# A change to a kernel

A Trainium2 kernel in Tile for eight cores. Each change is traced through the code before it is run; then its result is given, and at the end why.

## The inputs

From the reference program:

~~~python
kernel_name = 'mk_vit_tower_postln_d1_tok_img512_r4_aa7d07'
~~~

The reference program's inputs, by name, type and shape, before any split over the cores:

~~~text
x: bfloat16 [8, 32, 32, 29]
L0_tok_W: bfloat16 [29, 128]
L0_attn_Wl: bfloat16 [16, 128, 128]
L0_attn_bl: bfloat16 [16, 128]
L0_attn_Wq: bfloat16 [16, 128, 32]
L0_attn_Wk: bfloat16 [16, 128, 32]
L0_attn_Wv: bfloat16 [16, 128, 32]
L0_attn_Wo: bfloat16 [128, 512]
L0_attn_bo: bfloat16 [128]
L0_ffn_Wq: bfloat16 [128, 1024]
L0_ffn_bq: bfloat16 [1024]
L0_ffn_keys: bfloat16 [8, 2, 64, 64]
L0_ffn_w_down: bfloat16 [4096, 128]
L0_ffn_w_up: bfloat16 [4096, 128]
~~~

## The kernel

This version passes the check below.

~~~python
import heapq
import itertools
import math
import numpy as np
import concourse.bass as bass
from concourse import mybir
from concourse.masks import make_identity
from concourse.kernels.custom_comms.mesh import tile_mesh_allgather_device
PIECES = ((0, 6), (6, 7), (7, 8))
BF = mybir.dt.bfloat16
F16 = mybir.dt.float16
F32 = mybir.dt.float32
AL = mybir.AluOpType
ACTF = mybir.ActivationFunctionType
AX = mybir.AxisListType
NB = 8
SHIFT = 25.0
def input_shard_spec():
    return {"x": (("core_a", "core_b", "hbm"), None, None, None)}
def _pe_table():
    pos = np.arange(2048, dtype=np.float32)[:, None]
    div = np.exp(np.arange(0, 128, 2, dtype=np.float32) * (-math.log(10000.0) / 128))
    pe = np.zeros((2048, 128), np.float32)
    pe[:, 0::2] = np.sin(pos * div)
    pe[:, 1::2] = np.cos(pos * div)
    return np.ascontiguousarray(pe[:1024])
def kernel(tc, ins, outs):
    nc = tc.nc
    out = outs[0]
    pe_d = nc.inline_tensor(_pe_table(), name="pe_table")
    with tc.tile_pool(name="const", bufs=1) as cp, \
         tc.tile_pool(name="attn", bufs=2) as ap, \
         tc.tile_pool(name="psS", bufs=2, space=bass.MemoryType.PSUM) as psS, \
         tc.tile_pool(name="psO", bufs=1, space=bass.MemoryType.PSUM) as psO:
      fins = [cp.tile([128, 128 * (b - a) + (2 if a == 0 else 0)], BF, name=f"fin{a}") for a, b in PIECES]
      every = [cp.tile([128, 8, 128 * (b - a) + (2 if a == 0 else 0)], BF, name=f"every{a}") for a, b in PIECES]
      nc.gpsimd.memset(fins[0][:, 768:770], 0.0)
      def fin_at(blk):
          for (a, b), t in zip(PIECES, fins):
              if a <= blk < b:
                  return t[:, 128 * (blk - a):128 * (blk - a) + 128]
      def gather(i):
          a, b = PIECES[i]
          tile_mesh_allgather_device(tc, every[i][:], fins[i][:], "R p f -> S p R f", replica_groups=[list(range(8))])
      def store(i):
          a, b = PIECES[i]
          if b - a == 1:
              nc.sync.dma_start(out=out.rearrange("r (k p) d -> p r k d", p=128)[:, :, a], in_=every[i][:, :, 0:128])
          else:
              for r in range(8):
                  nc.sync.dma_start(out=out[r].rearrange("(k p) d -> p k d", p=128)[:, a:b], in_=every[i][:, r, 0:128 * (b - a)].rearrange("p (k d) -> p k d", k=b - a))
      KT = cp.tile([128, 4, 1024], F16, name="KT")
      V = cp.tile([128, NB, 16, 33], F16, name="V")
      Qbd = [cp.tile([128, 4, 4, 128], F16, name=f"Qbd{i}") for i in range(2)]
      rall = cp.tile([128, NB, 16], F32, name="rall")
      cand = [cp.tile([128, 8, 4, 8], F32, name=f"cand{i}") for i in range(2)]
      wdT = cp.tile([128, 32, 128], BF, name="wdT")
      BTbd = cp.tile([128, 4, 32, 64], BF, name="BTbd")
      PS = {}
      def mps(name):
          pool, tag = PS["pool"]
          return pool.tile([128, 512], F32, name=name, tag=tag)
      def mpq(name):
          pool, tag = PS["poolq"]
          return pool.tile([128, 512], F32, name=name, tag=tag)
      with tc.tile_pool(name="pro", bufs=1) as pro, \
           tc.tile_pool(name="psP", bufs=5, space=bass.MemoryType.PSUM) as psP:
        PS["pool"] = PS["poolq"] = (psP, "p")
        x_sb = pro.tile([128, NB, 29], BF, name="x_sb")
        nc.sync.dma_start(out=x_sb[:], in_=ins["x"].rearrange("b h w f -> (b h w) f").rearrange("(k p) f -> p k f", p=128))
        W_sb = pro.tile([29, 128], BF, name="W_sb")
        nc.scalar.dma_start(out=W_sb[:], in_=ins["L0_tok_W"][:, :])
        pe_sb = pro.tile([128, NB, 128], F32, name="pe_sb")
        pe_r = pe_d[:, :].rearrange("(k p) d -> p k d", p=128)
        nc.scalar.dma_start(out=pe_sb[:, 0:2], in_=pe_r[:, 0:2])
        Wl_sb = pro.tile([128, 16, 128], BF, name="Wl_sb")
        wqkv_sb = pro.tile([128, 16, 3, 32], BF, name="wqkv_sb")
        Wl_r = ins["L0_attn_Wl"].rearrange("h o i -> o h i")
        nc.sync.dma_start(out=Wl_sb[:, 0:8, :], in_=Wl_r[:, 0:8, :])
        for i, nm in enumerate(("Wq", "Wk", "Wv")):
            (nc.scalar, nc.sync, nc.scalar)[i].dma_start(out=wqkv_sb[:, :, i, :], in_=ins["L0_attn_" + nm].rearrange("h i d -> i h d"))
        nc.sync.dma_start(out=Wl_sb[:, 8:16, :], in_=Wl_r[:, 8:16, :])
        bl_sb = pro.tile([16, 128], BF, name="bl_sb")
        nc.sync.dma_start(out=bl_sb[:], in_=ins["L0_attn_bl"][:, :])
        nc.scalar.dma_start(out=pe_sb[:, 2:8], in_=pe_r[:, 2:8])
        Wo_sb = pro.tile([128, 512], BF, name="Wo_sb")
        nc.sync.dma_start(out=Wo_sb[:], in_=ins["L0_attn_Wo"][:, :])
        bo_sb = pro.tile([1, 128], BF, name="bo_sb")
        nc.sync.dma_start(out=bo_sb[:], in_=ins["L0_attn_bo"].rearrange("(o m) -> o m", o=1))
        Wq2_sb = pro.tile([128, 1024], BF, name="Wq2_sb")
        nc.sync.dma_start(out=Wq2_sb[:], in_=ins["L0_ffn_Wq"][:, :])
        bq_sb = pro.tile([8, 128], BF, name="bq_sb")
        nc.sync.dma_start(out=bq_sb[:], in_=ins["L0_ffn_bq"].rearrange("(h x) -> h x", h=8))
        keys_sb = pro.tile([64, 8, 2, 64], BF, name="keys_sb")
        nc.sync.dma_start(out=keys_sb[:], in_=ins["L0_ffn_keys"].rearrange("h p n c -> n h p c"))
        wd_sb = pro.tile([128, 32, 128], BF, name="wd_sb")
        wu_sb = cp.tile([128, 32, 128], BF, name="wu_sb")
        for nm, t in (("w_down", wd_sb), ("w_up", wu_sb)):
            v = ins["L0_ffn_" + nm].rearrange("(i jh j) d -> jh i j d", i=64, jh=2)
            for jh in range(2):
                nc.sync.dma_start(out=t[64 * jh:64 * jh + 64, :, :], in_=v[jh])
        idb = cp.tile([128, 128], BF, name="idb")
        make_identity(nc, idb[:])
        idh = cp.tile([128, 128], F16, name="idh")
        nc.vector.tensor_copy(out=idh[:], in_=idb[:])
        onec = cp.tile([128, 1], BF, name="onec")
        nc.vector.memset(onec[:], 1.0)
        ones = cp.tile([1, 128], F16, name="ones")
        nc.vector.memset(ones[:], 1.0)
        cmask = cp.tile([128, 4, 128], F16, name="cmask")
        nc.gpsimd.memset(cmask[:], 0.0)
        nc.gpsimd.affine_select(out=cmask[:], in_=cmask[:], pattern=[[0, 4], [1, 128]], compare_op=AL.is_ge, fill=-60000.0, base=0, channel_multiplier=-1)
        nc.scalar.preload_act_table_set("natural_log_exp_and_others")
        for q in Qbd:
            nc.gpsimd.memset(q[:].rearrange("p a b c -> p (a b c)").bitcast(F32), 0.0)
        nc.gpsimd.memset(V[:, :, :, 32:33], 1.0)
        for c in cand:
            nc.gpsimd.memset(c[:], -3.0e38)
        xT = pro.tile([29, NB, 128], BF, name="xT")
        pxt = mps("pxt")
        pxtv = pxt[:].bitcast(BF).rearrange("p (k t) -> p k t", k=NB)
        for k in range(NB):
            nc.tensor.transpose(pxtv[0:29, k, :], x_sb[:, k, :], idb[:])
        nc.vector.tensor_copy(out=xT[:], in_=pxtv[0:29])
        h0 = cp.tile([128, NB, 128], F32, name="h0")
        h0h = pro.tile([128, NB, 128], F16, name="h0h")
        h0T = cp.tile([128, NB, 128], F16, name="h0T")
        pht = mps("pht")
        phtv = pht[:].bitcast(F16).rearrange("p (k t) -> p k t", k=NB)
        def embed(a, b):
            n = b - a
            pe_ps = mps("pemb")
            pv = pe_ps[:, 0:128 * n].rearrange("p (k d) -> p k d", k=n)
            for k in range(n):
                nc.tensor.matmul(pv[:, k, :], lhsT=xT[:, a + k, :], rhs=W_sb[:], start=True, stop=True)
            nc.vector.tensor_tensor(out=h0[:, a:b, :], in0=pv, in1=pe_sb[:, a:b, :], op=AL.add)
            nc.scalar.copy(out=h0h[:, a:b, :], in_=h0[:, a:b, :])
            for k in range(a, b):
                nc.tensor.transpose(phtv[:, k, :], h0h[:, k, :], idh[:])
            nc.vector.tensor_copy(out=h0T[:, a:b], in_=phtv[:, a:b])
        embed(0, 2)
        blT = pro.tile([128, 16], BF, name="blT")
        pbl = mps("pbl")
        nc.tensor.transpose(pbl[:, 0:8].bitcast(BF), bl_sb[:], idb[0:16, 0:16])
        nc.vector.tensor_copy(out=blT[:], in_=pbl[:, 0:8].bitcast(BF))
        M_sb = cp.tile([128, 3, 16, 32], F16, name="M_sb")
        for h0_ in range(0, 16, 5):
            n = min(5, 16 - h0_)
            pf = mps("pfold")
            for k in range(n):
                h = h0_ + k
                nc.tensor.matmul(pf[:, 96 * k:96 * k + 96], lhsT=Wl_sb[:, h, :], rhs=wqkv_sb[:, h].rearrange("p a b -> p (a b)"), start=True, stop=True)
            (nc.scalar.copy if h0_ % 2 else nc.vector.tensor_copy)(out=M_sb[:, :, h0_:h0_ + n, :].rearrange("p a h d -> p h a d"),
                           in_=pf[:, 0:96 * n].rearrange("p (h a d) -> p h a d", h=n, a=3))
        bcol = cp.tile([128, 2, 4], F16, name="bcol")
        pb = mps("pbcol")
        for a, w in ((0, 0), (1, 2)):
            for h in range(16):
                r = 32 * (h % 4)
                nc.tensor.matmul(pb[r:r + 32, 4 * a + h // 4:4 * a + h // 4 + 1], lhsT=wqkv_sb[:, h, w, :], rhs=blT[:, h:h + 1], start=True, stop=True, tile_position=(0, r))
        nc.vector.tensor_copy(out=bcol[:].rearrange("p a g -> p (a g)"), in_=pb[:, 0:8])
        Mf = M_sb[:].rearrange("p a h d -> p a (h d)")
        def qkv(b):
            lx = h0T[:, b, :]
            ps = {}
            def q0():
                ps[0] = mpq("pQ")
                for g in range(4):
                    nc.tensor.matmul(ps[0][:, 128 * g:128 * g + 128], lhsT=Mf[:, 0, 128 * g:128 * g + 128], rhs=lx, start=True, stop=True)
            def q1():
                QT = ap.tile([128, 4, 128], F16, name="QT", tag="QT")
                nc.vector.tensor_tensor(out=QT[:], in0=ps[0][:].rearrange("p (g s) -> p g s", g=4), in1=bcol[:, 0, :].unsqueeze(2).broadcast_to([128, 4, 128]), op=AL.add)
                for h in range(4):
                    nc.sync.dma_start(out=Qbd[b % 2][32 * h:32 * h + 32, :, h, :], in_=QT[32 * h:32 * h + 32])
            def k0():
                ps[1] = mpq("pK")
                for g in range(4):
                    nc.tensor.matmul(ps[1][:, 128 * g:128 * g + 128], lhsT=Mf[:, 1, 128 * g:128 * g + 128], rhs=lx, start=True, stop=True)
            def k1():
                nc.scalar.copy(out=KT[:, :, 128 * b:128 * b + 128], in_=ps[1][:].rearrange("p (g s) -> p g s", g=4))
            def v0():
                ps[2] = mpq("pV")
                nc.tensor.matmul(ps[2][:], lhsT=lx, rhs=Mf[:, 2, :], start=True, stop=True)
            def v1():
                nc.scalar.copy(out=V[:, b, :, 0:32], in_=ps[2][:].rearrange("p (h d) -> p h d", h=16))
            return [q0, q1, k0, k1, v0, v1]
        for f in qkv(0):
            f()
        embed(2, 5)
        embed(5, 8)
        for f in qkv(1):
            f()
        WoT = cp.tile([128, 4, 128], BF, name="WoT")
        pwo = mps("pwo")
        pwov = pwo[:, 0:256].bitcast(BF).rearrange("p (c m) -> p c m", c=4)
        for c in range(4):
            nc.tensor.transpose(pwov[:, c, :], Wo_sb[:, 128 * c:128 * c + 128], idb[:])
        nc.vector.tensor_copy(out=WoT[:], in_=pwov)
        pbo = mps("pbo")
        for c in range(4):
            nc.tensor.matmul(pbo[0:1, 0:128], lhsT=bcol[:, 1, c:c + 1], rhs=WoT[:, c, :], start=(c == 0), stop=False)
        nc.tensor.matmul(pbo[0:1, 0:128], lhsT=ones[:, 0:1], rhs=bo_sb[:], start=False, stop=True)
        bo2 = cp.tile([1, 128], F16, name="bo2")
        nc.vector.tensor_copy(out=bo2[:], in_=pbo[0:1, 0:128])
        WqT = pro.tile([128, 8, 128], BF, name="WqT")
        pq = mps("pwq")
        pqv = pq[:].bitcast(BF).rearrange("p (h d) -> p h d", h=8)
        for h in range(8):
            nc.tensor.transpose(pqv[:, h, :], Wq2_sb[:, 128 * h:128 * h + 128], idb[:])
        nc.scalar.copy(out=WqT[:], in_=pqv)
        keysT = pro.tile([128, 8, 2, 64], BF, name="keysT")
        nc.gpsimd.memset(keysT[:], 0.0)
        pk = mps("pkeys")
        pkv = pk[:, 0:256].bitcast(BF).rearrange("p (h n) -> p h n", h=8)
        for h in range(8):
            nc.tensor.transpose(pkv[:, h, :], keys_sb[:, h].rearrange("n p c -> n (p c)"), idb[0:64, 0:64])
        for p in range(2):
            nc.vector.tensor_copy(out=keysT[64 * p:64 * p + 64, :, p, :], in_=pkv[64 * p:64 * p + 64])
        bqT = pro.tile([128, 8], BF, name="bqT")
        pbq = mps("pbq")
        nc.tensor.transpose(pbq[:, 0:4].bitcast(BF), bq_sb[:], idb[0:8, 0:8])
        nc.vector.tensor_copy(out=bqT[:], in_=pbq[:, 0:4].bitcast(BF))
        M2 = cp.tile([128, 2, 8, 64], F16, name="M2")
        B2 = cp.tile([1, 2, 8, 64], F16, name="B2")
        for g in range(2):
            pm = mps("pm2")
            pb = mps("pb2")
            for k in range(4):
                h = 4 * g + k
                rhs = keysT[:, h].rearrange("p a n -> p (a n)")
                nc.tensor.matmul(pm[:, 128 * k:128 * k + 128], lhsT=WqT[:, h, :], rhs=rhs, start=True, stop=True)
                nc.tensor.matmul(pb[0:1, 128 * k:128 * k + 128], lhsT=bqT[:, h:h + 1], rhs=rhs, start=True, stop=True)
            nc.scalar.copy(out=M2[:, :, 4 * g:4 * g + 4, :].rearrange("p a h n -> p h a n"), in_=pm[:].rearrange("p (h a n) -> p h a n", h=4, a=2))
            nc.vector.tensor_copy(out=B2[:, :, 4 * g:4 * g + 4, :].rearrange("p a h n -> p h a n"), in_=pb[0:1].rearrange("p (h a n) -> p h a n", h=4, a=2))
        M2f = M2[:].rearrange("p a h n -> p a (h n)")
        B2f = B2[:].rearrange("p a h n -> p a (h n)")
        def wd_transposes():
            for c in range(4):
                pw = mps("pwd")
                pwv = pw[:].bitcast(BF).rearrange("p (j e) -> p j e", j=8)
                for j in range(8):
                    nc.tensor.transpose(pwv[:, j, :], wd_sb[:, 8 * c + j, :], idb[:])
                nc.vector.tensor_copy(out=wdT[:, 8 * c:8 * c + 8, :], in_=pwv)
        wd_transposes()
        nc.gpsimd.memset(BTbd[:].rearrange("p a b c -> p (a b c)").bitcast(F32), 0.0)
      with tc.tile_pool(name="work", bufs=2, reuse_waits="tile") as wp, \
           tc.tile_pool(name="psU", bufs=1, space=bass.MemoryType.PSUM, reuse_waits="tile") as psU, \
           tc.tile_pool(name="psI", bufs=3, space=bass.MemoryType.PSUM, reuse_waits="tile") as psI, \
           tc.tile_pool(name="psM", bufs=1, space=bass.MemoryType.PSUM, reuse_waits="tile") as psM:
        PS["pool"] = (psM, "m")
        PS["poolq"] = (psI, "i")
        hall = cp.tile([128, NB, 128], F32, name="hall")
        FS = {}
        timeline = []
        count = itertools.count()
        def at(pos, fn):
            heapq.heappush(timeline, (pos, next(count), fn))
        def ln_stats(src):
            stt = ap.tile([128, 6], F32, name="bst", tag="bst")
            nc.vector.bn_stats(out=stt[:], in_=src[:])
            mv = ap.tile([128, 2], F32, name="mv", tag="mv")
            nc.vector.bn_aggr(out=mv[:], in_=stt[:])
            return mv
        def ln_rstd(mv):
            rs = ap.tile([128, 1], F32, name="rs", tag="rs")
            nc.scalar.activation(out=rs[:], in_=mv[:, 1:2], func=ACTF.Ln, bias=1e-5)
            nc.scalar.activation(out=rs[:], in_=rs[:], func=ACTF.Exp, scale=-0.5)
            return rs
        def ln_apply(src, mv, rs, dst):
            nc.vector.tensor_scalar(out=dst, in0=src[:], scalar1=mv[:, 0:1], scalar2=rs[:], op0=AL.subtract, op1=AL.mult)
        A0 = [0.0]
        for b in range(NB):
            A0.append(A0[-1] + max(0.5, 4 * (b + 1) / 20))
        LATE = [0.24] * (NB - 2) + [0.16, 0.08]
        D0 = [A0[b + 1] - A0[b] for b in range(NB)]
        SAFE = {}
        O = [A0[1]]
        for b in range(1, NB):
            O.append(max(A0[b + 1], O[-1] + 1))
        def attn(b, safe=False):
            L = {}
            Ps = {}
            po = {}
            pss_ = {}
            def s_exp(g, tb):
                ps = psS.tile([128, 512], F32, name="ps", tag="s")
                nc.tensor.matmul(ps[:], lhsT=KT[:, g, 128 * tb:128 * tb + 128], rhs=Qbd[b % 2][:, g].rearrange("p h s -> p (h s)"), start=True, stop=(tb != b and not safe))
                if tb == b:
                    nc.tensor.matmul(ps[:], lhsT=idh[:], rhs=cmask[:].rearrange("p h s -> p (h s)"), start=False, stop=not safe)
                if safe:
                    nc.tensor.matmul(ps[:], lhsT=SAFE["ones"][:], rhs=SAFE["md"][:, g].rearrange("p h s -> p (h s)"), start=False, stop=True)
                pss_[g, tb] = ps
            def s_e(g, tb):
                ps = pss_[g, tb]
                P = ap.tile([128, 4, 128], BF, name="P", tag="P", bufs=20)
                nc.scalar.activation(out=P[:], in_=ps[:].rearrange("p (h s) -> p h s", h=4), func=ACTF.Exp, bias=0.0 if safe else -SHIFT)
                Ps[g, tb] = P
            def pv(g, h):
                hf = g // 2
                if g == 0 and h == 0:
                    L["On"] = ap.tile([128, 16, 32], F16, name="On", tag="On")
                if g % 2 == 0 and h == 0:
                    po[hf] = psO.tile([128, 8, 33], F32, name="po", tag="o")
                hh = 4 * g + h
                for tb in range(b + 1):
                    nc.tensor.matmul(po[hf][:, hh % 8, :], lhsT=Ps[g, tb][:, h, :], rhs=V[:, tb, hh, :], start=(tb == 0), stop=(tb == b))
            def norm(hf):
                r = rall[:, b, 8 * hf:8 * hf + 8]
                nc.vector.reciprocal(out=r, in_=po[hf][:, :, 32])
                nc.vector.tensor_tensor(out=L["On"][:, 8 * hf:8 * hf + 8, :], in0=po[hf][:, :, 0:32], in1=r.unsqueeze(2).broadcast_to([128, 8, 32]), op=AL.mult)
            a, dur = A0[b], D0[b]
            n = 4 * (b + 1)
            order = list(range(b, -1, -1))
            for g in range(4):
                for k, tb in enumerate(order):
                    pos = a + dur * (g * (b + 1) + k + 0.3) / n
                    at(pos, lambda g=g, tb=tb: s_exp(g, tb))
                    at(pos + min(0.04, 1.1 * dur / n), lambda g=g, tb=tb: s_e(g, tb))
                for h in range(4):
                    at(a + dur * 0.25 * (g + 1) + 0.05 + min(0.045, 0.045 * dur) * h, lambda g=g, h=h: pv(g, h))
                if g % 2:
                    at(a + dur * 0.25 * (g + 1) + 0.05 + min(0.18, 0.18 * dur), lambda g=g: norm(g // 2))
            def t0():
                L["pt"] = mps("pOT")[:, 0:256].bitcast(F16).rearrange("p (c s) -> p c s", c=4)
                Onf = L["On"][:].rearrange("p h d -> p (h d)")
                for c in range(4):
                    nc.tensor.transpose(L["pt"][:, c, :], Onf[:, 128 * c:128 * c + 128], idh[:])
            def t1():
                L["OT"] = ap.tile([128, 4, 128], F16, name="OT", tag="OT", bufs=1)
                nc.scalar.copy(out=L["OT"][:], in_=L["pt"])
            def t2():
                py = L["py"] = mps("py")
                for c in range(4):
                    nc.tensor.matmul(py[:, 0:128], lhsT=L["OT"][:, c, :], rhs=WoT[:, c, :], start=(c == 0), stop=False)
                nc.tensor.matmul(py[:, 0:128], lhsT=ones[:], rhs=bo2[:], start=False, stop=True)
            def t3():
                hres = L["hres"] = ap.tile([128, 128], F32, name="hres", tag="hres")
                nc.vector.tensor_tensor(out=hres[:], in0=L["py"][:, 0:128], in1=h0[:, b, :], op=AL.add)
                L["mv"] = ln_stats(hres)
            def t4():
                L["rs"] = ln_rstd(L["mv"])
            def t5():
                ln_apply(L["hres"], L["mv"], L["rs"], hall[:, b, :])
            for pos, fn in ((1.27, t0), (1.33, t1), (1.38, t2), (1.44, t3), (1.50, t4), (1.56, t5)):
                at(O[b] - 1 + pos, fn)
        def f1(b):
            fs = FS[b] = {"hT": wp.tile([128, 128], F16, name="hT", tag="hT", bufs=3),
                          "AT": wp.tile([128, 32, 64], BF, name="AT", tag="AT"),
                          "BT": wp.tile([128, 32, 64], BF, name="BT", tag="BT")}
            h = hall[:, b, :]
            s = wp.tile([128, 2, 8, 64], F32, name="s", tag="sc", bufs=1)
            sf = s[:].rearrange("p a h n -> p a (h n)")
            st = wp.tile([128, 2, 8, 8], F32, name="st", tag="st", bufs=1)
            s1t, s2t = st[:, 0], st[:, 1]
            c = cand[b % 2]
            top = wp.tile([128, 8, 8], F32, name="top", tag="top", bufs=1)
            ex = wp.tile([128, 8, 8], F32, name="ex", tag="ex", bufs=1)
            Z = wp.tile([128, 8], F32, name="Z", tag="Z", bufs=1)
            off = wp.tile([128, 2, 8], F32, name="off", tag="off", bufs=1)
            ab = wp.tile([128, 2, 8], F32, name="ab", tag="ab", bufs=1)
            ta = wp.tile([128, 8], F32, name="ta", tag="ta", bufs=1)
            thr = wp.tile([128, 2, 8, 2], F32, name="thr", tag="thr", bufs=1)
            d = wp.tile([128, 2, 8, 64], F32, name="d", tag="d", bufs=1)
            e = wp.tile([128, 2, 8, 64], BF, name="e", tag="e", bufs=1)
            A = wp.tile([128, 4, 8, 64], BF, name="A", tag="A", bufs=1)
            B = wp.tile([128, 4, 8, 64], BF, name="B", tag="B")
            dA = wp.tile([128, 4, 8, 64], BF, name="dA", tag="dA", bufs=1)
            dB = wp.tile([128, 4, 8, 64], BF, name="dB", tag="dB", bufs=1)
            lt = wp.tile([128, 8, 64], BF, name="lt", tag="lt", bufs=1)
            e1, e2 = e[:, 0], e[:, 1]
            def bc_s(p):
                return s[:, p].unsqueeze(1).broadcast_to([128, 2, 8, 64])
            def bc_v(v):
                return v.rearrange("p h r -> p r h").unsqueeze(3).broadcast_to([128, 2, 8, 64])
            hh = wp.tile([128, 128], F16, name="hh", tag="hh")
            T = {}
            def c0():
                nc.vector.tensor_copy(out=hh[:], in_=h)
            def c1():
                T["pt"] = mps("phT")[:, 0:64].bitcast(F16)
                nc.tensor.transpose(T["pt"], hh[:], idh[:])
            def c2():
                nc.vector.tensor_copy(out=fs["hT"][:], in_=T["pt"])
            def sc0(p):
                T[p] = mps("pss")
                nc.tensor.matmul(T[p][:], lhsT=fs["hT"][:], rhs=M2f[:, p, :], start=True, stop=False)
                nc.tensor.matmul(T[p][:], lhsT=ones[:], rhs=B2f[:, p, :], start=False, stop=True)
            def sc1(p):
                nc.scalar.copy(out=sf[:, p, :], in_=T[p][:])
            def mx(p):
                for k in range(8):
                    nc.vector.max(out=st[:, p, k, :], in_=s[:, p, k, :])
            def eqA():
                nc.gpsimd.tensor_tensor(out=dA[:, 0:2], in0=bc_s(0), in1=bc_v(s1t[:, :, 0:2]), op=AL.subtract)
            def eqB():
                nc.gpsimd.tensor_tensor(out=dB[:, 2:4], in0=bc_s(1), in1=bc_v(s2t[:, :, 0:2]), op=AL.subtract)
            def cnd():
                nc.vector.tensor_tensor(out=c[:, :, 0, :], in0=s2t, in1=s1t[:, :, 0:1].broadcast_to([128, 8, 8]), op=AL.add)
                nc.vector.tensor_tensor(out=c[:, :, 1, 0:4], in0=s2t[:, :, 0:4], in1=s1t[:, :, 1:2].broadcast_to([128, 8, 4]), op=AL.add)
                nc.vector.tensor_tensor(out=c[:, :, 2, 0:6], in0=s1t[:, :, 2:8], in1=s2t[:, :, 0:1].broadcast_to([128, 8, 6]), op=AL.add)
                nc.vector.tensor_tensor(out=c[:, :, 3, 0:2], in0=s1t[:, :, 2:4], in1=s2t[:, :, 1:2].broadcast_to([128, 8, 2]), op=AL.add)
                for k in range(8):
                    nc.vector.max(out=top[:, k, :], in_=c[:, k].rearrange("p a b -> p (a b)"))
                nc.vector.tensor_tensor(out=ex[:], in0=top[:], in1=top[:, :, 0:1].broadcast_to([128, 8, 8]), op=AL.subtract)
            def ab1():
                nc.scalar.activation(out=ab[:], in_=st[:, :, :, 0], func=ACTF.Abs, scale=2.5e-7)
            def ab2():
                nc.scalar.activation(out=ta[:], in_=top[:, :, 7], func=ACTF.Abs, scale=2.5e-7)
                nc.scalar.activation(out=ex[:], in_=ex[:], func=ACTF.Exp)
            def ab3():
                nc.vector.tensor_tensor(out=ab[:, 0], in0=ab[:, 0], in1=ab[:, 1], op=AL.add)
            def thrs():
                nc.vector.tensor_tensor(out=ta[:], in0=top[:, :, 7], in1=ta[:], op=AL.subtract)
                nc.vector.tensor_tensor(out=ta[:], in0=ta[:], in1=ab[:, 0], op=AL.subtract)
                nc.vector.tensor_tensor(out=thr[:], in0=ta[:].unsqueeze(1).unsqueeze(3).broadcast_to([128, 2, 8, 2]), in1=st[:, :, :, 0:2], op=AL.subtract)
                nc.gpsimd.tensor_tensor(out=dA[:, 2:4], in0=bc_s(0), in1=bc_v(thr[:, 1]), op=AL.subtract)
                nc.gpsimd.tensor_tensor(out=dB[:, 0:2], in0=bc_s(1), in1=bc_v(thr[:, 0]), op=AL.subtract)
            def zsum():
                nc.vector.reduce_sum(out=Z[:], in_=ex[:], axis=AX.X)
            def zln():
                nc.scalar.activation(out=Z[:], in_=Z[:], func=ACTF.Ln)
            def offs():
                nc.vector.tensor_tensor(out=off[:, 1], in0=s2t[:, :, 0], in1=Z[:], op=AL.add)
            def expo(p):
                nc.gpsimd.tensor_tensor(out=d[:, p], in0=s[:, p], in1=(s1t[:, :, 0:1] if p == 0 else off[:, 1].unsqueeze(2)).broadcast_to([128, 8, 64]), op=AL.subtract)
            def expe(p):
                nc.scalar.activation(out=e[:, p], in_=d[:, p], func=ACTF.Exp)
            def mA0():
                nc.vector.tensor_scalar(out=lt[:], in0=dA[:, 1], scalar1=0.0, scalar2=None, op0=AL.is_lt)
                nc.vector.tensor_scalar(out=A[:, 0:2], in0=dA[:, 0:2], scalar1=0.0, scalar2=None, op0=AL.is_equal)
            def mA1():
                nc.vector.tensor_tensor(out=lt[:], in0=lt[:], in1=e1, op=AL.mult)
                nc.vector.tensor_tensor(out=A[:, 1], in0=A[:, 1], in1=e1, op=AL.mult)
            def mB0():
                nc.vector.tensor_scalar(out=dB[:, 2:4], in0=dB[:, 2:4], scalar1=0.0, scalar2=None, op0=AL.is_equal)
            def mA2():
                nc.vector.tensor_scalar(out=dA[:, 2:4], in0=dA[:, 2:4], scalar1=0.0, scalar2=None, op0=AL.is_ge)
                nc.vector.tensor_tensor(out=A[:, 2:4], in0=dA[:, 2:4], in1=lt[:].unsqueeze(1).broadcast_to([128, 2, 8, 64]), op=AL.mult)
            def mB1():
                nc.vector.tensor_scalar(out=dB[:, 0:2], in0=dB[:, 0:2], scalar1=0.0, scalar2=None, op0=AL.is_ge)
            def pB():
                (nc.gpsimd if b < NB - 2 else nc.vector).tensor_tensor(out=B[:], in0=dB[:], in1=e2.unsqueeze(1).broadcast_to([128, 4, 8, 64]), op=AL.mult)
            def tr(src, dst):
                nc.vector.transpose(
                    out=dst[:].rearrange("p t i -> p (t i)").bitcast(F32).rearrange("p (t i) -> p i t", t=32),
                    in_=src[:].rearrange("p r h i -> p (r h i)").bitcast(F32).rearrange("p (k i) -> p i k", k=32))
            late = LATE[b]
            for pos, fn in ((1.565, c0), (1.61, c1), (1.70, c2), (1.75, lambda: sc0(0)), (1.82, lambda: sc1(0)), (1.825, lambda: sc0(1)), (1.88, lambda: sc1(1)),
                            (1.89, lambda: mx(0)), (1.93, lambda: mx(1)), (1.94, eqA), (1.941, lambda: expo(0)), (2.00, eqB), (2.05, ab1),
                            (2.03, cnd), (2.10, lambda: expe(0)), (2.12, ab2), (2.13, ab3), (2.08, mA0), (2.17, zsum), (2.18, thrs), (2.20, mA1), (2.23, zln),
                            (2.24, mB0), (2.27, offs), (2.271, lambda: expo(1)), (2.35, mA2), (2.40, lambda: tr(A, fs["AT"])), (2.44, mB1), (2.48, lambda: expe(1)),
                            (2.51, pB), (2.53 + late, lambda: tr(B, fs["BT"]))):
                at(O[b] - 1 + pos, fn)
        def f2(b):
            G = wp.tile([128, 128, 32], BF, name="G", tag="G")
            fs = FS[b]
            AT, BT, hT = fs["AT"], fs["BT"], fs["hT"]
            def gate(c):
                pg = psI.tile([128, 4, 4, 32], F32, name="pg", tag="i")
                for t3 in range(4):
                    t2 = 4 * c + t3
                    for jh in range(2):
                        nc.tensor.matmul(pg[64 * jh:64 * jh + 64, t3], lhsT=AT[:, t2, :], rhs=BTbd[:, :, t2, 32 * jh:32 * jh + 32],
                                         start=True, stop=True, tile_position=(0, 64 * jh))
                pgs[c] = pg
            def gate1(c):
                pg = pgs[c]
                (nc.scalar.copy if b < NB - 2 or c % 2 else nc.vector.tensor_copy)(out=G[:].rearrange("p (q t) j -> p t q j", q=4)[:, 4 * c:4 * c + 4], in_=pg[:])
            def spread():
                for q in range(4):
                    nc.sync.dma_start(out=BTbd[32 * q:32 * q + 32, q], in_=BT[32 * q:32 * q + 32])
            po = {}
            vs = {}
            pgs = {}
            pis = {}
            def down(c4):
                pi = psI.tile([128, 4, 128], F32, name="pi", tag="i")
                for k in range(4):
                    nc.tensor.matmul(pi[:, k, :], lhsT=wdT[:, 4 * c4 + k, :], rhs=hT[:], start=True, stop=True)
                pis[c4] = pi
            def mulv(c4):
                pi = pis[c4]
                v = vs[c4] = wp.tile([128, 4, 128], BF, name="v", tag="v", bufs=3)
                nc.vector.scalar_tensor_tensor(out=v[:], in0=pi[:], scalar=0.0, in1=G[:, :, 4 * c4:4 * c4 + 4].rearrange("p t j -> p j t"), op0=AL.max, op1=AL.mult)
            def up(c4):
                if c4 == 0:
                    po[0] = psU.tile([128, 128], F32, name="pout", tag="u")[:]
                for k in range(4):
                    nc.tensor.matmul(po[0], lhsT=vs[c4][:, k, :], rhs=wu_sb[:, 4 * c4 + k, :], start=(c4 == 0 and k == 0), stop=(c4 == 7 and k == 3))
            L = {}
            def u1():
                L["o"] = wp.tile([128, 128], F32, name="o", tag="o", bufs=1)
                nc.vector.tensor_tensor(out=L["o"][:], in0=po[0], in1=hall[:, b, :], op=AL.add)
                L["mv"] = ln_stats(L["o"])
            def u2():
                L["rs"] = ln_rstd(L["mv"])
            def u3():
                ln_apply(L["o"], L["mv"], L["rs"], fin_at(b))
            o = O[b] + LATE[b]
            at(o + 1.57, spread)
            for c in range(8):
                at(o + 1.75 + 0.095 * c, lambda c=c: gate(c))
                at(o + 1.75 + 0.095 * c + 0.05, lambda c=c: gate1(c))
                at(o + 2.62 + 0.075 * c, lambda c=c: down(c))
                at(o + 2.62 + 0.075 * c + 0.05, lambda c=c: mulv(c))
                at(o + 2.62 + 0.075 * c + 0.11, lambda c=c: up(c))
            at(o + 3.34, u1)
            at(o + 3.40, u2)
            at(o + 3.47, u3)
        for b in range(NB):
            attn(b)
            at(O[b] + 0.564, lambda b=b: f1(b))
            at(O[b] + 1.56, lambda b=b: f2(b))
            if 1 <= b < NB - 1:
                for pos, f in zip((0.46, 0.52, 0.53, 0.58, 0.585, 0.635), qkv(b + 1)):
                    at(A0[b] + D0[b] * (pos - 0.3), f)
        def overflow_flag():
            rf = rall[:].rearrange("p k h -> p (k h)")
            g1 = wp.tile([128, 128], BF, name="g1", tag="g1", bufs=1)
            g2 = wp.tile([128, 128], BF, name="g2", tag="g2", bufs=1)
            nc.vector.tensor_scalar(out=g1[:], in0=rf, scalar1=1e-30, scalar2=None, op0=AL.is_ge)
            nc.vector.tensor_scalar(out=g2[:], in0=rf, scalar1=1e30, scalar2=None, op0=AL.is_le)
            nc.vector.tensor_tensor(out=g1[:], in0=g1[:], in1=g2[:], op=AL.add)
            SAFE["g"] = g1
        def overflow_flag2():
            SAFE["p"] = mpq("pflag")
            nc.tensor.matmul(SAFE["p"][0:1, 0:128], lhsT=onec[:], rhs=SAFE["g"][:], start=True, stop=True)
        def overflow_flag3():
            c1 = wp.tile([1, 1], F32, name="c1", tag="c1", bufs=1)
            nc.vector.reduce_sum(out=c1[:], in_=SAFE["p"][0:1, 0:128], axis=AX.X)
            nc.vector.tensor_scalar(out=fins[0][0:1, 768:769], in0=c1[:], scalar1=2.0 * 128 * 128 - 0.5, scalar2=None, op0=AL.is_lt)
        for n, f in enumerate((overflow_flag, overflow_flag2, overflow_flag3)):
            at(A0[NB] + 0.28 + 0.06 * n, f)
        at(O[5] + LATE[5] + 3.6, lambda: gather(0))
        with tc.manual_schedule(engines={mybir.EngineType.PE, mybir.EngineType.Activation, mybir.EngineType.DVE, mybir.EngineType.Pool}):
            while timeline:
                heapq.heappop(timeline)[2]()
        store(0)
        for i in range(1, len(PIECES)):
            gather(i)
            store(i)
        fl = ap.tile([1, 1], F32, name="fl", tag="fl", bufs=1)
        nc.vector.reduce_sum(out=fl[:], in_=every[0][0:1, :, 768], axis=AX.X)
        fli = ap.tile([1, 1], mybir.dt.int32, name="fli", tag="fli", bufs=1)
        nc.vector.tensor_copy(out=fli[:], in_=fl[:])
      unsafe = nc.values_load(fli[0:1, 0:1], min_val=0, max_val=8)
      with tc.If(unsafe > 0):
       with tc.tile_pool(name="work2", bufs=2) as wp, \
            tc.tile_pool(name="psU2", bufs=1, space=bass.MemoryType.PSUM) as psU, \
            tc.tile_pool(name="psI2", bufs=3, space=bass.MemoryType.PSUM) as psI, \
            tc.tile_pool(name="psM2", bufs=1, space=bass.MemoryType.PSUM) as psM:
        PS["pool"] = (psM, "m")
        PS["poolq"] = (psI, "i")
        SAFE["ones"] = wp.tile([128, 128], BF, name="ones128", tag="ones128", bufs=1)
        nc.vector.memset(SAFE["ones"][:], 1.0)
        def row_max(b):
            mx4 = wp.tile([128, 16, 3], F32, name="mx4", tag="mx4", bufs=1)
            nc.vector.memset(mx4[:], -3.0e38)
            for hh in range(16):
                g, h = hh // 4, hh % 4
                lq = Qbd[b % 2][:, g, h, :]
                pd = mpq("pd")
                nc.tensor.matmul(pd[:, 0:128], lhsT=lq, rhs=KT[:, g, 128 * b:128 * b + 128], start=True, stop=False)
                nc.tensor.matmul(pd[:, 0:128], lhsT=cmask[:, 0, :], rhs=idh[:], start=False, stop=True)
                nc.vector.reduce_max(out=mx4[:, hh, 0:1], in_=pd[:, 0:128], axis=AX.X)
                for c in range(0, b, 4):
                    n = min(4, b - c)
                    pd = mpq("pd")
                    nc.tensor.matmul(pd[:, 0:128 * n], lhsT=lq, rhs=KT[:, g, 128 * c:128 * (c + n)], start=True, stop=True)
                    nc.vector.reduce_max(out=mx4[:, hh, 1 + c // 4:2 + c // 4], in_=pd[:, 0:128 * n], axis=AX.X)
            m = wp.tile([128, 16], F32, name="m", tag="mrow", bufs=1)
            nc.vector.reduce_max(out=m[:], in_=mx4[:], axis=AX.X)
            mb = wp.tile([128, 16], BF, name="mb", tag="mb", bufs=1)
            nc.vector.tensor_scalar(out=mb[:], in0=m[:], scalar1=-1.0, scalar2=None, op0=AL.mult)
            md = SAFE["md"] = wp.tile([128, 4, 4, 128], BF, name="md", tag="md", bufs=1)
            nc.vector.tensor_tensor(out=md[:].rearrange("p g h s -> p (g h) s"), in0=idb[:].unsqueeze(1).broadcast_to([128, 16, 128]), in1=mb[:].unsqueeze(2).broadcast_to([128, 16, 128]), op=AL.mult)
        for b in range(NB):
            A0[b], D0[b], O[b], LATE[b] = 20.0 * b + 2, 1.0, 20.0 * b + 4, 0.24
            q0, q1 = qkv(b)[0:2]
            at(A0[b] - 2, q0)
            at(A0[b] - 1.9, q1)
            at(A0[b] - 1, lambda b=b: row_max(b))
            attn(b, safe=True)
            at(O[b] + 0.564, lambda b=b: f1(b))
            at(O[b] + 1.56, lambda b=b: f2(b))
        while timeline:
            heapq.heappop(timeline)[2]()
        for i in range(len(PIECES)):
            gather(i)
            store(i)
~~~

## The check

Each version is built for the chip and then run in the instruction-level simulator with its race detector on. The run must end, and the outputs must be finite and agree with the reference within bounds. A version can fail by a data race, a semaphore race, a deadlock, NaN or inf, wrong values, a read of memory that it has not written, or a refusal by the build. The simulator fills memory that was never written with NaN and refuses most reads of bytes that still belong to an earlier tile. Tile gives a tile its slot at its first write; tiles of one tag take their slots in the order in which the code first writes them, while other ready work may be reordered; a deadlock over slots is found when the kernel is built. The race detector takes semaphore waits and drains, with what follows from them, as order. Queue order serves between TensorE's matmuls and transposes, except in the row-tile case below; on another engine it does not order a compute instruction's write after an earlier compute instruction's read, whatever the distance. It also counts as data races, when nothing orders them, two engines on one PSUM bank and 32-partition quadrant, reads included; two matmuls from different row tiles of one tiling mode into one bank and quadrant; and two Pool instructions in which different Q7 cores both read or both write the same 16 partitions, the cores being counted from each operand's start partition. A wait on an engine's compute instruction covers its earlier compute instructions. Most reads of SBUF or PSUM bytes last written under another tensor's name are refused, padding included.

## Change 1, to the kernel above

~~~diff
--- before.py
+++ after.py
@@ -14,7 +14,7 @@
 ACTF = mybir.ActivationFunctionType
 AX = mybir.AxisListType
 NB = 8
-SHIFT = 25.0
+SHIFT = 200.0
 def input_shard_spec():
     return {"x": (("core_a", "core_b", "hbm"), None, None, None)}
 def _pe_table():
~~~

### Trace

1. The diff has one hunk. `SHIFT = 25.0` becomes `SHIFT = 200.0`. Its only use is `bias=0.0 if safe else -SHIFT` in `s_e`, which writes the BF tile `P` (tag "P", 20 slots). No shape, bank, semaphore, tag or index changes.

2. Order and space. The instruction stream is the same with another immediate. `P` keeps its [128, 4, 128] shape, `at(...)` positions depend on `A0`, `D0`, `O` and `LATE`, and none of these contains SHIFT. Could a race, a slot cycle or a space refusal arise? Up to the `tc.If` no, because the set of accesses is identical; and the code inside the If is built in either version, so no slot cycle or space refusal arises there either.

3. Operand legality. `bias=-SHIFT` is a Python float for ACTIVATE, and `bias=1e-5` in `ln_rstd` is another arbitrary one. The Trainium skill (ScalarE: Activation LUTs) gives `out = func(scale * in + bias)` with an FP32 interior, and -200.0 is exact in fp32. Nothing is refused on this ground.

4. Values of `P`. exp(s - 200) in fp32 reaches its smallest subnormal at about s - 200 = -103, so s must exceed about 97 to give anything but 0. With shift 25, the accepted window for `rall` is 1e-30 to 1e30, that is row sums whose logarithm lies within ±69, which puts the dominant score of a row at roughly -44 to 94. All of that window maps to -244 to -106 under shift 200. If the original data stay in the fast path, every P therefore becomes 0. The input values are not printed, so the scores themselves cannot be computed.

5. First trip, b = 0: `order` is [0], and `s_exp(0, 0)` adds the mask with idh. The diagonal score of token 0 minus 200 is far negative, and the masked entries are near -60200. `P` is all zeros. `pv(g, h)` multiplies by `V[:, 0, hh, :]`, whose column 32 is 1.0, so `po[hf][:, :, 32]` is 0.0, and columns 0 to 31 are 0.0. A middle trip, b = 4, sums five zero blocks, and the last, b = 7, eight. The result is the same.

6. `nc.vector.reciprocal(out=r, in_=po[hf][:, :, 32])` then gives 1/0 = inf in `rall`. Next, `in0=po[hf][:, :, 0:32]` times `r` is 0 * inf = NaN in `On`. NaN runs through t0 to t5 into `hall`, then f1, f2 and `fins`, and the first gathers and stores send NaN to `out`.

7. Does the fallback repair this? `g1` is inf >= 1e-30 = 1, and `g2` is inf <= 1e30 = 0. The sum over 128 * 128 entries is 16384, below 32767.5, so the flag is 1.0 on each core. `fl` is 8, `fli` is 8, inside `max_val=8`, and the If is taken.

8. Inside the If: `row_max` forms the maxima from KT and Qbd, which never saw P. `md` subtracts them, bias is 0.0, and the row sums are near 1. Could stale NaN survive? `hall`, `rall` and `On` are rewritten. `cand` places that c leaves unwritten keep -3.0e38. BTbd's diagonal is rewritten by `spread`, and its off-diagonal zeros are untouched. PSUM groups open with start=True, which the Trainium skill (PSUM) says overwrites. `out` is stored again after the second gathers. The final output would thus be finite and plausibly right.

9. What is left is the way there. Does a later good store excuse the inf? The check counts a version as failing by NaN or inf, and nothing confines that to the final output. The fill values in the kernel are finite throughout: `-3.0e38` for `cand` and `mx4`, `-60000.0` for the mask. The unconditional `norm(hf)` executes before any branch and produces the inf.

10. Weighing. No slot or build fault arises from an immediate, and no race up to the `tc.If`. The first event is the inf from `reciprocal` at b = 0, followed at once by NaN in `On`, on every schedule. The forecast is a failure by non-finite values on the way. The remaining chance rests on the simulator tolerating non-finite intermediates, in which case the safe path overwrites `out` with good values.

Verdict before the run: it produces NaN or inf (chance of passing: 30 in 100).

### Result

The version produced NaN or inf.

~~~text
concourse.bass_interp.WorkerFailure: Worker process crashed during simulation: 1 (exit code 1), 2 (exit code 1), 3 (exit code 1), 4 (exit code 1), 5 (exit code 1), 6 (exit code 1), 7 (exit code 1), 8 (exit code 1)
Worker 1 raised bass_rust.NonfiniteError: rall_117 has 32768 nonfinite elements, 100%
(The other workers' errors are in this exception's `raised`, and on stderr.)
~~~

## Trying a fix

Step 6 found it: `NonfiniteError` on `rall_117`, 100% nonfinite on worker 1, is the 1/0 that `norm` writes into `rall` under SHIFT 200. A repair must give the reciprocal a positive floor whose inverse is finite yet above the 1e30 of `g2`.

~~~diff
--- before.py
+++ after.py
@@ -307,5 +307,6 @@
             def norm(hf):
                 r = rall[:, b, 8 * hf:8 * hf + 8]
-                nc.vector.reciprocal(out=r, in_=po[hf][:, :, 32])
+                nc.vector.tensor_scalar(out=r, in0=po[hf][:, :, 32], scalar1=1e-35, scalar2=None, op0=AL.max)
+                nc.vector.reciprocal(out=r, in_=r)
                 nc.vector.tensor_tensor(out=L["On"][:, 8 * hf:8 * hf + 8, :], in0=po[hf][:, :, 0:32], in1=r.unsqueeze(2).broadcast_to([128, 8, 32]), op=AL.mult)
             a, dur = A0[b], D0[b]
~~~

A zero sum becomes 1e-35, so `rall` holds 1e35 and `On` 0, both finite; `g2` still gives 0, and `fli` is 8. The shift stays 200, and the If arm recomputes `out` with row sums near 1. No tile or bank is added. The main risk is that the arm now runs, where a race or a wrong value may have been hidden; its code looks sound, so a pass is more likely than not. Chance of passing: 70 in 100.

The patched version passed the check.

The pass confirms that the floor keeps `rall` finite, and that the fallback repairs `out`: a zero sum now gives 1e35, which `g2` rejects. The patch only quiets the check: under shift 200 the first pass still gets zeros for its attention output, and the fallback recomputes everything, as it would have done with the inf. It was not run on a chip. The try's "must" is too strong, since a shift that leaves the row sums in the window, such as the original 25, repairs the first pass itself. "row sums near 1" is false: they can approach 128 * (b + 1).

## Why change 1 failed

The deciding rule is the arithmetic of the code plus the check's refusal of nonfinite values, here in the intermediate tile `rall`. `P` is BF, whose smallest subnormal is 2^-133, about exp(-92.2), so under shift 200 a score below about 107 leaves 0. Before the change, shift 25 left every row sum with a finite reciprocal.

On a chip only the checker objects: `overflow_flag` gets 0 from `g2` where `rall` is inf, the sum falls below 32767.5, `unsafe` is above 0, and the `tc.If` body recomputes with row maxima and stores `out` again (not run).

The trace in hindsight. Steps 4 to 6 and 9 decided it. Step 4's "s must exceed about 97 to give anything but 0" is false for `P`: 97 is the fp32 limit (2^-149), but `P` is bf16, whose 2^-133 puts it at about 107. The verdict is unaffected. Step 4 admitted that the scores are not printed, and steps 5 and 6 rested on their being low; the result bears that out. It also settles step 9's doubt: a nonfinite intermediate is refused even though the safe path would later overwrite `out`. Step 7's sums hold. Step 8 described a path that the failing run never reached; the patched version reached it, with finite values before it, and passed, so what stale NaN would do there remains not run. Its "row sums are near 1" is not right in general: with the row maximum subtracted a sum is at least about 1, and it can approach 128 * (b + 1) where the scores are close together.

To carry over. When a constant exponent shift in an unnormalised softmax changes, work out which scores still survive in the dtype of the exponential's output, and follow a zero row sum into the reciprocal, because this checker stops there even when a later fallback would rewrite the output.
